# A change to a kernel

A Trainium2 kernel in raw Bass. Each change is traced through the code before it is run; then its result is given, and at the end why.

## The inputs

The reference program's inputs, by name, type and shape:

~~~text
x: float32 [8, 64, 256]
ctx_1024: float32 [8, 1601, 256]
L0_xattn_ln_gamma: float32 [256]
L0_xattn_ln_beta: float32 [256]
L0_xattn_w_q: float32 [256, 1024]
L0_xattn_w_kv: float32 [256, 2048]
L0_xattn_w_out: float32 [1024, 256]
L0_xattn_b_out: float32 [256]
L0_xattn_gate: float32 [1]
L0_attn_Wq: float32 [256, 512]
L0_attn_Wk: float32 [256, 512]
L0_attn_Wv: float32 [256, 512]
L0_attn_Wo: float32 [512, 256]
L0_attn_bo: float32 [256]
L0_ffn_W_router: float32 [256, 8]
L0_ffn_b_router: float32 [8]
L0_ffn_W1: float32 [8, 256, 1024]
L0_ffn_b1: float32 [8, 1024]
L0_ffn_W2: float32 [8, 1024, 256]
L0_ffn_b2: float32 [8, 256]
~~~

## The kernel

This version passes the check below. Parts that the changes do not touch are left out, as marked.

~~~python
from contextlib import ExitStack
import concourse.bass as bass
from concourse import mybir
# ... lines 4 to 9 stand in the diff
P = 128
B, Q, D = 8, 64, 256
S = 1601
H, DH = 16, 64
TOK = B * Q
MT = TOK // P
DT = D // P
TPB = H * Q // P
GT = 4
GW = GT * P
NG = B * TPB // GT
GPB = NG // B
SJ = (S + P - 1) // P
SL = S - (SJ - 1) * P
NSLOT = NG * SJ
CNW = 2 * D + 2
# ... lines 26 to 31 left out
PR = 4
LH, LD = 8, 64
HID = LH * LD
HP = HID // P
# ... lines 36 to 41 stand in the diff
SPREAD = CHAIN_AT[2] + CHAIN_LEN
LAST = dict(zip((2, 4, 6, 7, 8, 11, 12, 14), range(SPREAD - DRAIN, CHAIN_LEN - 1)))
W_HI_AT = SPREAD - 5
# ... lines 45 to 67 left out
def build(nc, x, ctx_n, ctx_t, gamma, beta, w_q, w_kt, w_v, w_out, b_out, gate, Wq, Wk, Wv, Wo, bo,
          W_router, b_router, W1, b1, W2, b2, out):
    with ExitStack() as es:
        def sb(name, shape, dt=F32):
            return es.enter_context(nc.sbuf_tensor(name, shape, dt))
# ... lines 73 to 78 stand in the diff
        bo_b = sb("bo_b", [P, D])
        tg = sb("tg", [P, 2])
        zero = sb("zero", [P, 1])
        mhalf = sb("mhalf", [P, 1])
        stats = sb("stats", [P, MT, 6])
        mv = sb("mv", [P, MT, 2])
        sd = sb("sd", [P, MT])
        rstd = sb("rstd", [P, MT])
        with nc.sbuf_tensor("stage_b", [P, 2, B, 2 * P], F32) as stage_b:
            pass
        with nc.sbuf_tensor("wv_sb", [P, DT, H * DH], F32) as wv_sb, \
                nc.sbuf_tensor("wout_sb", [P, TPB, D], F32) as wout_sb:
            pass
        h_hi = sb("h_hi", [P, FT, TOK], F32R)
        with nc.sbuf_tensor("wkt_sb", [P, TPB, D], F32) as wkt_sb:
            pass
        with nc.sbuf_tensor("oT", [P, TPB, TOK], F32) as oT:
            pass
        with nc.sbuf_tensor("stage_a", [P, 2, B, 2 * P], F32) as stage_a:
            pass
        h_lo = sb("h_lo", [P, FT, TOK], F32R)
# ... lines 100 to 103 left out
        b1_sb = sb("b1_sb", [P, NE, FT])
        b2_sb = sb("b2_sb", [NE, D])
        eidx = sb("eidx", [P, NE])
# ... lines 107 to 109 left out
        logit = sb("logit", [P, MT, NE])
        top = sb("top", [P, MT, 8])
        topi = sb("topi", [P, MT, 8], U32)
        topf = sb("topf", [P, MT, 2])
# ... lines 114 to 116 left out
        tw = sb("tw", [P, MT, 2])
        sel = sb("sel", [P, MT, NE])
        gw = sb("gw", [P, MT, NE])
        gwT = sb("gwT", [NE, TOK])
        score_scope = ExitStack()
        def ssb(name, shape):
            return score_scope.enter_context(nc.sbuf_tensor(name, shape, F32R))
# ... lines 124 to 129 left out
        def csb(name, shape):
            return chain_scope.enter_context(nc.sbuf_tensor(name, shape, F32))
        lw_sb = csb("lw_sb", [P, 3, DT, HID])
        ln_out = csb("ln_out", [P, 2, D])
        lnT = csb("lnT", [P, 2, DT, P])
        ke = csb("ke", [P, 2, HP, P])
        qe = csb("qe", [P, 2, HID])
# ... lines 137 to 145 stand in the diff
            pass
        lnT_hi = sb("lnT_hi", [P, DT, TOK], F32R)
        with nc.sbuf_tensor("cmax", [P, 2, GW], F32) as cmax:
            pass
        lnT_lo = sb("lnT_lo", [P, DT, TOK], F32R)
        mcol = sb("mcol", [P, GT])
        rsum = sb("rsum", [P, GT])
        with nc.sbuf_tensor("u_sb", [P, GT, D], F32) as u_sb:
            pass
        h_f = sb("h_f", [P, 2, TOK])
        with nc.sbuf_tensor("xnT", [P, DT, TOK], F32) as xnT:
# ... lines 157 to 159 left out
        def lsb(name, shape, dt=F32):
            return loop_scope.enter_context(nc.sbuf_tensor(name, shape, dt))
        cn = lsb("cn", [P, SJ, CNW], F32R)
        pro_scope = ExitStack()
        def psb(name, shape, dt=F32):
            return pro_scope.enter_context(nc.sbuf_tensor(name, shape, dt))
# ... lines 166 to 182 left out
        def tsb(name, shape, dt=F32):
            return tail.enter_context(nc.sbuf_tensor(name, shape, dt))
        w1_hi = tsb("w1_hi", [P, 2, DT, FF], F32R)
        w1_lo = tsb("w1_lo", [P, 2, DT, FF], F32R)
# ... lines 187 to 192 stand in the diff
        wps = es.enter_context(nc.psum_tensor("wps", [P, 2, 512], F32))
        trp = [sps[:, 0, :], sps[:, 1, :]]
        up, wp = wps[:, 0, :], wps[:, 1, :]
# ... lines 196 to 224 left out
        scores_ok = sem("scores_ok")
# ... lines 226 to 231 left out
        mbc_ok = sem("mbc_ok")
# ... lines 233 to 246 left out
        chain_dve = [sem(f"chain_dve{m}") for m in range(MT)]
# ... lines 248 to 251 left out
        b2_added = sem("b2_added")
        w1_in = [sem(f"w1_in{i}") for i in range(2)]
        w2_in = [sem(f"w2_in{i}") for i in range(2)]
        whi_ok = sem("whi_ok")
        w_ready = sem("w_ready")
        h_ok = sem("h_ok")
        hf_ok = sem("hf_ok")
        hh_ok = sem("hh_ok")
        hl_ok = sem("hl_ok")
        y_ok = sem("y_ok")
# ... lines 262 to 267 stand in the diff
        def fixed(v):
            return isinstance(v, int) and v <= 0
        def wait(eng, s, v):
            if not fixed(v):
                eng.wait_ge(s, v)
# ... lines 273 to 280 left out
        def w_quarter(s, part):
            if part < DT:
# ... lines 283 to 288 stand in the diff
            return (slice(0, (MT - 1) * P), slice((MT - 1) * P, TOK))[p]
        def small_h(f):
            return slice((f % (FT // 2)) * P, (f % (FT // 2) + 1) * P)
# ... lines 292 to 297 left out
        def hbank(f):
            return [trp[0], trp[1], up, wp][f % 4]
# ... lines 300 to 327 left out
        def _(sp):
# ... lines 329 to 367 left out
            def qk_stored():
                for i in range(STAGED):
                    sp.wait_ge(qk_out[i], 16 * (TPB // STAGED))
            def load_weights():
                sp.dma_start(wv_sb[:], w_v.rearrange("(t p) n -> p t n", p=P)).then_inc(tw_in, 16)
                sp.dma_start(wout_sb[:], w_out.rearrange("(t p) n -> p t n", p=P)).then_inc(tw_in, 16)
                sp.dma_start(wo_sb[:], Wo.rearrange("(t p) n -> p t n", p=P)).then_inc(tw_in, 16)
                sp.dma_start(wr_sb[:], W_router.rearrange("(t p) n -> p t n", p=P)).then_inc(tw_in, 16)
                sp.dma_start(br_b[:], b_router.partition_broadcast(P)).then_inc(tw_in, 16)
                sp.dma_start(bout_b[:], b_out.partition_broadcast(P)).then_inc(tw_in, 16)
                sp.dma_start(bo_b[:], bo.partition_broadcast(P)).then_inc(tw_in, 16)
# ... lines 379 to 389 stand in the diff
            for i in range(1, NPASS - 1):
                load_pass(i, 1)
            load_pass(NPASS - 1, NPASS - 1)
            sp.wait_ge(scores_ok, NSLOT)
# ... lines 394 to 410 stand in the diff
        def _(pool):
            steps = [0]
            def link(ins):
                steps[0] += 1
                ins.then_inc(pool_step, 1)
                pool.wait_ge(pool_step, steps[0])
# ... lines 417 to 422 stand in the diff
                last = pool.memset(cn[:, j, D:D + 2].bitcast(F32), 1.0)
            last.then_inc(ones_ok, 1)
            pool.iota(eidx[:], pattern=[[1, NE]], base=0, channel_multiplier=0,
                      allow_small_or_imprecise_dtypes=True).then_inc(eidx_ok, 1)
            def split(src, hi, lo, hi_count, done):
# ... lines 428 to 430 left out
                pool.tensor_tensor(hi, src, z.broadcast_to(tuple(src.shape)), ALU.add).then_inc(split_hi, 1)
                pool.wait_ge(split_hi, hi_count + 1)
                pool.tensor_tensor(lo, src, hi.bitcast(F32), ALU.subtract).then_inc(done, 1)
# ... lines 434 to 445 left out
                split_pass(i, 1)
            split_pass(NPASS - 1, NPASS - 1)
# ... lines 448 to 469 stand in the diff
            act.activation(sd[:], mv[:, :, 1], ACT.Sqrt).then_inc(sd_ok, 1)
            def q_high(t):
                act.wait_ge(pro_q, t + 1)
                act.activation(qT_hi[:, t, :], q_bank(t), ACT.Copy, scale=float(DH) ** -0.5).then_inc(pro_qh, 1)
# ... lines 474 to 538 left out
            def chain(m, o):
                r, bank = m % 2, chain_bank(m)
# ... lines 541 to 559 left out
                elif o == 7:
                    after_pe("QT")
                    act.activation(lqT[:, r, :, :].rearrange("p t q -> p (t q)"), bank,
                                   ACT.Copy).then_inc(chain_act[m], 1)
                elif o == 10:
                    after_pe("OT")
                    act.activation(lo_T[:, r, :, :].rearrange("p t q -> p (t q)"), bank,
                                   ACT.Copy).then_inc(chain_act[m], 1)
                elif o == 13:
# ... lines 569 to 572 left out
                    act.activation(lnT_hi[:, :, m * P:(m + 1) * P], ps, ACT.Copy).then_inc(chain_act[m], 1)
                    act.activation(lnT[:, r, :, :], ps, ACT.Copy).then_inc(chain_act[m], 1)
# ... lines 575 to 584 stand in the diff
                act.wait_ge(h_ok, p * FT + (f + 1))
                wait(act, hl_ok, p * FT + (f - 1))
                act.activation(h_f[:, f % 2, c], hbank(f)[:, c], ACT.Relu, bias=b1_ap(i, s, f)).then_inc(hf_ok, 1)
            act.wait_ge(tw_in, 16 * NTW)
            act.activation(tg[:, 1:2], tg[:, 0:1], ACT.Tanh).then_inc(tanh_ok, 1)
            for k in range(NSLOT, SPREAD):
                for m in chains_in(k, 1):
                    chain(m, k - CHAIN_AT[m])
                if k < DRAIN:
                    slot(0, k, k)
# ... lines 595 to 608 stand in the diff
                if f % (FT // 2) == 0:
                    act.wait_ge(h_ok, FT + (x + 1) * (FT // 2))
# ... lines 611 to 627 stand in the diff
            def step(ins):
                steps[0] += 1
# ... lines 630 to 637 left out
            dve.tensor_scalar(mv[:, :, 1], mv[:, :, 1], 1.0 + EPS, EPS + EPS * EPS, ALU.mult, ALU.add).then_inc(var_ok, 1)
# ... lines 639 to 744 left out
            def chain(m, o):
                r, bank = m % 2, chain_bank(m)
                x_m = x_sb[:, m, :]
# ... lines 748 to 751 left out
                def after(name):
                    dve.wait_ge(chain_dve[m], DVE_NO[name])
                def done(ins):
                    ins.then_inc(chain_dve[m], 1)
                def norm_stats(x_step, a, b):
                    after(x_step)
                    done(dve.bn_stats(stats[:, m, :], x_m))
                    after(a)
                    done(dve.bn_aggr(mv[:, m, :], stats[:, m, :]))
                    after(b)
# ... lines 762 to 769 stand in the diff
                    done(dve.tensor_reduce(lmax[:, m, w, :], heads(bank), AX.X, ALU.max))
                    after(a)
                    done(dve.tensor_tensor(heads(buf), heads(bank),
# ... lines 773 to 813 left out
                elif o == 13:
                    after_act("lnT2")
                    cols = slice(m * P, (m + 1) * P)
                    if m == 0:
                        dve.wait_ge(mbc_ok, NG)
                    done(dve.tensor_tensor(lnT_lo[:, :, cols], bank[:, 0:D].rearrange("p (t q) -> p t q", q=P),
                                           lnT_hi[:, :, cols].bitcast(F32), ALU.subtract))
                elif o == 14:
# ... lines 822 to 824 left out
                    done(dve.max(top[:, m, :], logit[:, m, :]))
                    after("top")
                    done(dve.tensor_tensor(tdiff[:, m:m + 1], top[:, m, 1:2], top[:, m, 0:1], ALU.subtract))
# ... lines 828 to 833 stand in the diff
                    after("1+e")
                    done(dve.reciprocal(tw[:, m, 0:1], tsum[:, m:m + 1]))
                    after("w0")
                    done(dve.tensor_tensor(tw[:, m, 1:2], tw[:, m, 0:1], texp[:, m:m + 1], ALU.mult))
                    after("w1")
                    done(dve.tensor_scalar(gw[:, m, :], eidx[:], topf[:, m, 0:1], tw[:, m, 0:1],
                                           ALU.is_equal, ALU.mult))
                    done(dve.tensor_scalar(sel[:, m, :], eidx[:], topf[:, m, 1:2], tw[:, m, 1:2],
# ... lines 842 to 847 stand in the diff
                if isinstance(i, int):
                    return gw[:, m, i * 2 + s:i * 2 + s + 1]
                return gw[:].rearrange("p m e -> p (m e)")[:, bass.ds(i * 2 + (m * NE + s), 1)]
            def split_h(p, f):
                c = h_cols(p)
                dve.wait_ge(hf_ok, p * FT + (f + 1))
                wait(dve, y_ok, p * FT + (f + 1 - FT))
                dve.tensor_copy(h_hi[:, f, c], h_f[:, f % 2, c]).then_inc(hh_ok, 1)
                dve.wait_ge(hh_ok, p * FT + (f + 1))
                dve.tensor_tensor(h_lo[:, f, c], h_f[:, f % 2, c], h_hi[:, f, c].bitcast(F32),
                                  ALU.subtract).then_inc(hl_ok, 1)
            def add_y(i, s, p, last=False):
                for m in tiles(p):
                    dve.wait_ge(y_ok, p * FT + (m + 1) * FT // MT if last else (p + 1) * FT)
                    dve.scalar_tensor_tensor(out=x_sb[:, m, :], in0=scp[:, m, 0:D], scalar=gate_ap(i, s, m),
                                             in1=x_sb[:, m, :], op0=ALU.mult, op1=ALU.add).then_inc(y_stage, 1)
                    dve.wait_ge(y_stage, tile_no(p, m) + 1)
                    dve.scalar_tensor_tensor(out=x_sb[:, m, :], in0=scp[:, m, D:2 * D], scalar=gate_ap(i, s, m),
                                             in1=x_sb[:, m, :], op0=ALU.mult, op1=ALU.add).then_inc(yc_ok, 1)
            for k in range(NSLOT, SPREAD):
                for m in chains_in(k, 1):
                    chain(m, k - CHAIN_AT[m])
                if k < DRAIN:
# ... lines 871 to 881 stand in the diff
                src = h_f[:, x, :].rearrange("p (f q) -> p f q", q=P)
                dve.tensor_copy(h_hi[:, fs, c], src).then_inc(hh_ok, FT // 2)
                dve.wait_ge(hh_ok, FT + (x + 1) * (FT // 2))
                dve.tensor_tensor(h_lo[:, fs, c], src, h_hi[:, fs, c].bitcast(F32),
                                  ALU.subtract).then_inc(hl_ok, FT // 2)
            chain(MT - 1, 15)
            dve.wait_ge(gates_pe, 1)
            dve.tensor_copy(gwT[:], hbank(3)[0:NE, :]).then_inc(gwT_ok, 1)
            add_y(0, 0, 0)
            dve.wait_ge(gates_pe, 2)
            dve.wait_ge(yc_ok, MT - 1)
            for x in range(2):
                dve.tensor_tensor(x_sb[:, 2 * x:2 * x + 2, :], x_sb[:, 2 * x:2 * x + 2, :],
# ... lines 895 to 910 stand in the diff
            for m in range(MT):
                pe.wait_ge(xn_ok, m + 1)
# ... lines 913 to 967 left out
            def times_context(i, u):
# ... lines 969 to 972 left out
                for t in range(GT):
# ... lines 974 to 979 left out
                    hi, lo = pt_hi[0:rows(j), r, cols], pt_lo[0:rows(j), r, cols]
# ... lines 981 to 1045 left out
            def chain(m, o):
# ... lines 1047 to 1052 left out
                def done(ins):
                    ins.then_inc(chain_pe[m], 1)
# ... lines 1055 to 1097 left out
                elif o in (8, 9):
# ... lines 1099 to 1104 left out
                    for t in range(HP):
                        for hr in head_rows:
                            h = slice(t * P + hr.start, t * P + hr.stop)
                            n0 = (b * HP + t) * LD
# ... lines 1109 to 1119 left out
                elif o == 11:
                    after_act("lo_T")
                    for t in range(HP):
                        ins = pe.matmul(bank[:, 0:D], lo_T[:, r, t, :], wo_sb[:, t, :],
                                        start=t == 0, stop=t == HP - 1)
                    done(ins)
# ... lines 1126 to 1132 stand in the diff
                    after_dve("lnT_lo")
                    for dt in range(DT):
                        ins = pe.matmul(bank[:, 0:NE], lnT[:, r, dt, :], wr_sb[:, dt, :],
                                        start=dt == 0, stop=dt == DT - 1)
                    done(ins)
            def h_tile(s, p, f, e):
                if f == 0:
                    pe.wait_ge(w_ready, e * 4 + DT)
                if isinstance(p, int) and p == 0:
                    if f == 0:
                        for m in tiles(0):
                            pe.wait_ge(chain_dve[m], DVE_NO["logit"])
                wait(pe, hf_ok, p * FT + (f - 3))
                c, n = h_cols(p), 0
                for dt in range(DT):
                    for w, v in ((w1_hi, lnT_hi), (w1_hi, lnT_lo), (w1_lo, lnT_hi)):
                        ins = pe.matmul(hbank(f)[:, c], w[:, s, dt, f * P:(f + 1) * P], v[:, dt, c],
                                        start=n == 0, stop=n == 5)
                        n += 1
                ins.then_inc(h_ok, 1)
            def y_tile(s, p, f, e):
                if f == 0:
                    pe.wait_ge(w_ready, (e + 1) * 4)
                pe.wait_ge(hl_ok, p * FT + (f + 1))
                for m in tiles(p):
                    if f == 0 and not (isinstance(p, int) and p < 2):
                        wait(pe, yc_ok, tile_no(p, m) - (MT - 1))
                    ms = slice(m * P, (m + 1) * P)
                    pe.matmul(scp[:, m, :], h_hi[:, f, ms], w2_sp[:, s, f, :], start=f == 0, stop=False)
# ... lines 1162 to 1172 stand in the diff
                if k < DRAIN:
                    slot(0, k, k)
                for m in chains_in(k, 0):
                    chain(m, k - CHAIN_AT[m])
            for n in range(2 * FT):
# ... lines 1178 to 1186 stand in the diff
                c, n = h_cols(1), 0
                for dt in range(DT):
                    for w, v in ((w1_hi, lnT_hi), (w1_hi, lnT_lo), (w1_lo, lnT_hi)):
                        ins = pe.matmul(hbank(f // (FT // 2))[:, small_h(f)], w[:, 0, dt, f * P:(f + 1) * P],
                                        v[:, dt, c], start=n == 0, stop=n == 5)
# ... lines 1192 to 1197 stand in the diff
            pe.wait_ge(chain_dve[MT - 1], DVE_NO["gw"])
# ... lines 1199 to 1241 stand in the diff
    from concourse.bass_utils import run_bass_kernel_spmd
    a = {k: np.asarray(v) for k, v in inputs.items()}
    inner = H * DH
# ... lines 1245 to 1273 left out
~~~

## The check

Each version is built for the chip and then run in the instruction-level simulator with its race detector on. The run must end, and the outputs must be finite and agree with the reference within bounds. A version can fail by a data race, a semaphore race, a deadlock, NaN or inf, wrong values, a read of memory that it has not written, or a refusal by the build. The simulator fills memory that was never written with NaN and refuses most reads of bytes that still belong to an earlier tile. The race detector takes semaphore waits and drains, with what follows from them, as order. Queue order serves between TensorE's matmuls and transposes, except in the row-tile case below; on another engine it does not order a compute instruction's write after an earlier compute instruction's read, whatever the distance. It also counts as data races, when nothing orders them, two engines on one PSUM bank and 32-partition quadrant, reads included; two matmuls from different row tiles of one tiling mode into one bank and quadrant; and two Pool instructions in which different Q7 cores both read or both write the same 16 partitions, the cores being counted from each operand's start partition. A wait on an engine's compute instruction covers its earlier compute instructions. Most reads of SBUF or PSUM bytes last written under another tensor's name are refused, padding included.

## Change 1, to the kernel above

~~~diff
--- before.py
+++ after.py
@@ -4,6 +4,7 @@
 F32 = mybir.dt.float32
 F32R = mybir.dt.float32r
 U32 = mybir.dt.uint32
+I32 = mybir.dt.int32
 ALU = mybir.AluOpType
 ACT = mybir.ActivationFunctionType
 AX = mybir.AxisListType
@@ -36,6 +37,12 @@
 NE, FF = 8, 1024
 FT = FF // P
 EPS = 1e-5
+TK = 2 * P
+NOV = 3
+NZ = NE - 1 + NOV
+NU = NZ + 1
+ROWS = NE * TOK
+ZERO_AT = 2 * SJ + 3
 DRAIN = (NG + 1) * SJ + V_O + 1
 CHAIN_AT = [NSLOT, NSLOT + 5, NSLOT + 15, DRAIN]
 CHAIN_LEN = 16
@@ -73,6 +80,9 @@
         def sem(name):
             return es.enter_context(nc.semaphore(name))
         qk_dram = nc.dram_tensor("qk_scratch", (B * TPB, P, DT * P), F32, kind="Internal").ap()
+        xg_dram = nc.dram_tensor("xg_scratch", (ROWS, D), F32, kind="Internal").ap()
+        yg_dram = nc.dram_tensor("yg_scratch", (ROWS, D), F32, kind="Internal").ap()
+        zrow = sb("zrow", [P, P])
         x_sb = sb("x_sb", [P, MT, D])
         ident = sb("ident", [P, P])
         bout_b = sb("bout_b", [P, D])
@@ -137,9 +147,19 @@
         kn = csb("kn", [P, 2, HID])
         v_sb = csb("v_sb", [P, 2, HID])
         cbd = csb("cbd", [P, 2, 2, HP, LD])
+        xln = csb("xln", [P, MT, D])
+        before_it = csb("before_it", [P, P])
+        all_ones = csb("all_ones", [P, P])
         lqT = ke
         lo_T = qe[:].rearrange("p r (t q) -> p r t q", q=P)
         chain_scope.close()
+        sparse_scope = ExitStack()
+        def zsb(name, shape, dt=F32):
+            return sparse_scope.enter_context(nc.sbuf_tensor(name, shape, dt))
+        xg_sb = zsb("xg_sb", [P, 2, 2, D])
+        ybuf = zsb("ybuf", [P, 2, 2, D])
+        ytok = zsb("ytok", [P, MT, 2, D])
+        sparse_scope.close()
         for n, size in enumerate((DT * S, DT * S, 2 * DT * GW, 2 * DT * GW)):
             sb(f"score_place{n}", [P, size])
         with nc.sbuf_tensor("raw", [P, RR, DT, P], F32) as raw:
@@ -187,6 +207,23 @@
         w2_sp = tsb("w2_sp", [P, 2, FT, 2 * D], F32R)
         w1_raw = tsb("w1_raw", [P, 2, DT, FF])
         w2_raw = tsb("w2_raw", [P, 2, FT, D])
+        tsb("under_p", [P, (SJ * CNW + 2 * SJ * GW + 2 * GW + 2 * PR * GW) - (6 * DT * FF + 6 * FT * D)])
+        onehot = tsb("onehot", [P, MT, 2, NE])
+        cnt = tsb("cnt", [P, MT, NE])
+        pos = tsb("pos", [P, MT, NE])
+        both = tsb("both", [P, MT, 2, NE])
+        slotf = tsb("slotf", [P, MT, 2])
+        slot_i = tsb("slot_i", [P, MT, 2], I32)
+        tw2 = tsb("tw2", [P, MT, 2])
+        tri = tsb("tri", [P, NE, NE])
+        trio = tsb("trio", [P, NE, NE])
+        counted = tsb("counted", [P, NE, NE])
+        overe = tsb("overe", [P, NE])
+        overi = tsb("overi", [P, NE])
+        pick = tsb("pick", [P, NOV, NE])
+        unit_f = tsb("unit_f", [P, NOV])
+        unit_i = tsb("unit_i", [P, NOV], I32)
+        b1_over = tsb("b1_over", [P, NOV, FT])
         tail.close()
         sps = es.enter_context(nc.psum_tensor("sps", [P, 2, 512], F32))
         scp = es.enter_context(nc.psum_tensor("scp", [P, GT, 512], F32))
@@ -262,6 +299,23 @@
         y_stage = sem("y_stage")
         yc_ok = sem("yc_ok")
         stored = sem("stored")
+        zero_ok = sem("zero_ok")
+        zeroed = sem("zeroed")
+        mats_ok = sem("mats_ok")
+        rank_ok = sem("rank_ok")
+        route = sem("route")
+        scattered = sem("scattered")
+        over_ok = sem("over_ok")
+        b1_in = sem("b1_in")
+        xg_in = [sem(f"xg_in{i}") for i in range(2)]
+        xt_pe = sem("xt_pe")
+        xt_hi_ok = sem("xt_hi_ok")
+        xt_lo_ok = sem("xt_lo_ok")
+        ya_ok = sem("ya_ok")
+        yb_ok = sem("yb_ok")
+        yg_out = [sem(f"yg_out{i}") for i in range(2)]
+        gathered = [sem(f"gathered{m}") for m in range(MT)]
+        add_ok = sem("add_ok")
         head_rows = (slice(0, Q), slice(Q, P))
         def chains_in(k, odd):
             return [m for m in range(odd, MT, 2) if 0 <= k - CHAIN_AT[m] < CHAIN_LEN]
@@ -283,6 +337,14 @@
                 return w1_raw[:, s, part, :], w1_hi[:, s, part, :], w1_lo[:, s, part, :]
             fs = slice((part - DT) * FT // 2, (part - DT + 1) * FT // 2)
             return w2_raw[:, s, fs, :], w2_sp[:, s, fs, 0:D], w2_sp[:, s, fs, D:2 * D]
+        xT_hi = lnT_hi[:].rearrange("p t (r q) -> p r t q", r=2)
+        xT_lo = lnT_lo[:].rearrange("p t (r q) -> p r t q", r=2)
+        def unit_done(w):
+            return 16 if w == 0 else 16 + FT * w
+        def low_count(w):
+            return 4 * (w + 1)
+        def b1_unit(w, f):
+            return b1_sb[:, w, f:f + 1] if w < NE else b1_over[:, w - NE, f:f + 1]
         def h_cols(p):
             if not isinstance(p, int) or p >= 2:
                 return slice(0, TOK)
@@ -379,11 +441,21 @@
                 sp.dma_start(tg[:, 0:1], gate.partition_broadcast(P)).then_inc(tw_in, 16)
                 sp.dma_start(b1_sb[:], b1).then_inc(tw_in, 16)
                 sp.dma_start(b2_sb[:], b2).then_inc(tw_in, 16)
+            def clear_rows():
+                sp.wait_ge(zero_ok, 1)
+                for dst in (xg_dram, yg_dram):
+                    n = ROWS // P
+                    v = dst.rearrange("(n p) d -> p n d", p=P)
+                    for h in range(DT):
+                        sp.dma_start(v[:, :, h * P:(h + 1) * P],
+                                     zrow[:].unsqueeze(1).broadcast_to((P, n, P))).then_inc(zeroed, 16)
             def load_pass(i, of):
                 for u in range(PASS):
                     if of == 0 and u == SJ:
                         qk_stored()
                         load_weights()
+                    if of == 0 and u == ZERO_AT:
+                        clear_rows()
                     for job in slot_jobs(of * PASS + u):
                         load_job(shift(job, -of), i)
             load_pass(0, 0)
@@ -394,17 +466,53 @@
             for i, w in ((1, Wk), (0, Wq), (2, Wv)):
                 sp.dma_start(lw_sb[:, i, :, :], w.rearrange("(t p) n -> p t n", p=P)).then_inc(lw_in, 16)
             sp.wait_ge(pv_ok, NSLOT)
-            def load_expert(e, i, s):
-                wait(sp, w_ready, (i * 2 + s - 1) * 4)
-                sp.dma_start(w1_raw[:, s, :, :], W1[e].rearrange("(t p) n -> p t n", p=P)).then_inc(w1_in[s], 16)
-                sp.dma_start(w2_raw[:, s, :, :], W2[e].rearrange("(t p) n -> p t n", p=P)).then_inc(w2_in[s], 16)
-            load_expert(0, 0, 0)
-            load_expert(1, 0, 1)
-            for i in range(1, NE // 2):
-                load_expert(i * 2, i, 0)
-                load_expert(i * 2 + 1, i, 1)
+            over_e = []
+            def rows_of(z):
+                if z < NE - 1:
+                    r0 = (z + 1) * TOK
+                else:
+                    r0 = over_e[z - (NE - 1)] * TOK + TK
+                return bass.ds(r0, TK)
+            def load_unit(w):
+                s = w % 2
+                if w >= 2:
+                    sp.wait_ge(w_ready, low_count(w - 2))
+                if w == NE:
+                    sp.wait_ge(over_ok, OVER_NO["unit"])
+                    for i in range(NOV):
+                        over_e.append(sp.value_load(unit_i[0:1, i:i + 1], min_val=0, max_val=NE - 1))
+                        sp.dma_start(b1_over[:, i, :], b1[:, bass.ds(over_e[i], 1), :]).then_inc(b1_in, 16)
+                e = bass.ds(w if w < NE else over_e[w - NE], 1)
+                sp.dma_start(w1_raw[:, s, :, :],
+                             W1[e, :, :].rearrange("o (t p) n -> p (o t) n", p=P)).then_inc(w1_in[s], 16)
+                sp.dma_start(w2_raw[:, s, :, :],
+                             W2[e, :, :].rearrange("o (t p) n -> p (o t) n", p=P)).then_inc(w2_in[s], 16)
+            def load_x(z):
+                if z == 0:
+                    sp.wait_ge(scattered, 16 * 2 * MT)
+                if z >= 2:
+                    sp.wait_ge(xt_pe, z - 1)
+                sp.dma_start(xg_sb[:, z % 2, :, :],
+                             xg_dram[rows_of(z), :].rearrange("(a p) d -> p a d", p=P)).then_inc(xg_in[z % 2], 16)
+            def store_y(z):
+                sp.wait_ge(yb_ok, z + 1)
+                if z >= NE:
+                    sp.wait_ge(yg_out[(z - 1) % 2], 16 * ((z - 1) // 2 + 1))
+                sp.dma_start(yg_dram[rows_of(z), :].rearrange("(a p) d -> p a d", p=P),
+                             ybuf[:, z % 2, :, :]).then_inc(yg_out[z % 2], 16)
+            load_unit(0)
+            load_unit(1)
+            load_unit(2)
+            load_x(0)
+            load_x(1)
+            for z in range(NZ):
+                if z + 3 < NU:
+                    load_unit(z + 3)
+                if z + 2 < NZ:
+                    load_x(z + 2)
+                store_y(z)
             for m in range(MT):
-                sp.wait_ge(yc_ok, (NE - 1) * MT + m + 1)
+                sp.wait_ge(add_ok, 2 * (m + 1))
                 sp.dma_start(out[P * m:P * (m + 1), :], x_sb[:, m, :]).then_inc(stored, 16)
             sp.wait_ge(stored, 16 * MT)
         @block.gpsimd
@@ -417,6 +525,7 @@
             link(pool.memset(ident[:], 0.0))
             link(pool.memset(zero[:], 0.0))
             link(pool.memset(mhalf[:], -0.5))
+            pool.memset(zrow[:], 0.0).then_inc(zero_ok, 1)
             pool.affine_select(out=ident[:], in_=ident[:], compare_op=ALU.not_equal, fill=1.0, base=0,
                                pattern=[[-1, P]], channel_multiplier=1).then_inc(ident_ok, 1)
             for j in range(SJ):
@@ -448,22 +557,50 @@
             def chain_rstd(m, which):
                 pool.wait_ge(chain_dve[m], DVE_NO[("eps1", "eps2")[which - 1]])
                 pool.tensor_tensor(rstd[:, m:m + 1], mv[:, m, 1:2], mhalf[:], ALU.pow).then_inc(chain_pool[m], 1)
-            def low_weights(i, s, part):
-                raw_w, hi, lo = w_quarter(s, part)
-                pool.wait_ge(whi_ok, (i * 2 + s) * 4 + part + 1)
+            def low_weights(w, part):
+                raw_w, hi, lo = w_quarter(w % 2, part)
+                pool.wait_ge(whi_ok, w * 4 + part + 1)
                 pool.tensor_tensor(lo, raw_w, hi.bitcast(F32), ALU.subtract).then_inc(w_ready, 1)
+            def scatter(m):
+                if m == 0:
+                    pool.wait_ge(zeroed, 16 * 2 * DT)
+                pool.wait_ge(route, ROUTE_NO["slot_b" if m == MT - 1 else "slot_a"])
+                pool.wait_ge(chain_dve[m], DVE_NO["ln2"])
+                for j in range(2):
+                    pool.indirect_dma_start(
+                        xg_dram, bass.IndirectOffsetOnAxis(slot_i[:, m, j:j + 1], 0),
+                        xln[:, m, :], None).then_inc(scattered, 16)
+            def gather(m):
+                for j in range(2):
+                    pool.indirect_dma_start(
+                        ytok[:, m, j, :], None, yg_dram,
+                        bass.IndirectOffsetOnAxis(slot_i[:, m, j:j + 1], 0)).then_inc(gathered[m], 16)
+            pool.wait_ge(scores_ok, NSLOT)
+            link(pool.memset(all_ones[:], 1.0))
+            pool.affine_select(out=before_it[:], in_=all_ones[:], compare_op=ALU.is_gt, fill=0.0, base=0,
+                               pattern=[[1, P]], channel_multiplier=-1).then_inc(mats_ok, 1)
             for m, which in ((0, 1), (1, 1), (0, 2), (2, 1), (1, 2), (3, 1), (2, 2)):
                 chain_rstd(m, which)
+            pool.wait_ge(mbc_ok, NG)
+            pool.iota(trio[:], pattern=[[1, NE], [-1, NE]], base=1, channel_multiplier=0,
+                      allow_small_or_imprecise_dtypes=True).then_inc(mats_ok, 1)
             for part in range(4):
-                low_weights(0, 0, part)
-            low_weights(0, 1, 0)
+                low_weights(0, part)
+            low_weights(1, 0)
             chain_rstd(3, 2)
-            for part in range(1, 4):
-                low_weights(0, 1, part)
-            for i in range(1, NE // 2):
-                for s in range(2):
-                    for part in range(4):
-                        low_weights(i, s, part)
+            for m in range(MT - 1):
+                scatter(m)
+            low_weights(1, 1)
+            scatter(MT - 1)
+            for part in range(2, 4):
+                low_weights(1, part)
+            for w in range(2, NU):
+                for part in range(4):
+                    low_weights(w, part)
+            for i in range(2):
+                pool.wait_ge(yg_out[i], 16 * (NZ // 2))
+            for m in range(MT):
+                gather(m)
         @block.scalar
         def _(act):
             act.wait_ge(var_ok, 1)
@@ -575,10 +712,12 @@
                 elif o == 15:
                     after_dve("diff")
                     act.activation(texp[:, m:m + 1], tdiff[:, m:m + 1], ACT.Exp).then_inc(chain_act[m], 1)
-            def high_weights(i, s, part):
+            def high_weights(w, part):
+                s = w % 2
                 raw_w, hi, _ = w_quarter(s, part)
-                act.wait_ge(w1_in[s] if part < DT else w2_in[s], 16 * (i + 1))
-                wait(act, y_ok, (i * 2 + s) * FT if not (isinstance(i, int) and i == 0) else 0)
+                act.wait_ge(w1_in[s] if part < DT else w2_in[s], 16 * (w // 2 + 1))
+                if w >= 2:
+                    act.wait_ge(y_ok, unit_done(w - 2))
                 act.activation(hi, raw_w, ACT.Copy).then_inc(whi_ok, 1)
             def relu(i, s, p, f):
                 c = h_cols(p)
@@ -595,14 +734,14 @@
                 for m in chains_in(k, 0):
                     chain(m, k - CHAIN_AT[m])
                 if k - W_HI_AT in range(4):
-                    high_weights(0, 0, k - W_HI_AT)
+                    high_weights(0, k - W_HI_AT)
             for n in range(2 * FT):
                 if n < FT:
                     relu(0, 0, 0, n)
                 if n in LAST:
                     chain(MT - 1, LAST[n])
                 if n % 4 == 2:
-                    high_weights(0, 1, n // 4)
+                    high_weights(1, n // 4)
             chain(MT - 1, 15)
             for f in range(FT):
                 x = f // (FT // 2)
@@ -611,17 +750,34 @@
                     act.wait_ge(hl_ok, FT)
                 act.activation(h_f[:, x, small_h(f)], hbank(x)[:, small_h(f)], ACT.Relu,
                                bias=b1_ap(0, 0, f)).then_inc(hf_ok, 1)
-            def experts(i, s, nxt):
+            def take_xt(z):
+                act.wait_ge(xt_pe, z + 1)
+                act.wait_ge(h_ok, FT * max(2, z + 1))
+                act.activation(xT_hi[:, z % 2, :, :], scp[:, 2 * (z % 2), :].rearrange("p (t q) -> p t q", t=DT),
+                               ACT.Copy).then_inc(xt_hi_ok, 1)
+            def take_y(z):
+                act.wait_ge(y_ok, unit_done(z + 1))
+                if z >= 2:
+                    act.wait_ge(yg_out[z % 2], 16 * (z // 2))
+                b0 = 2 * (z % 2)
+                act.activation(ybuf[:, z % 2, :, :], scp[:, b0:b0 + 2, 0:D], ACT.Copy).then_inc(ya_ok, 1)
+            def relu_z(z, f):
+                p = z + 2
+                act.wait_ge(h_ok, p * FT + (f + 1))
+                act.wait_ge(hl_ok, p * FT + (f - 1))
+                act.activation(h_f[:, f % 2, 0:TK], hbank(f)[:, 0:TK], ACT.Relu,
+                               bias=b1_unit(z + 1, f)).then_inc(hf_ok, 1)
+            take_xt(0)
+            for z in range(NZ):
+                if z == NE - 1:
+                    act.wait_ge(b1_in, 16 * NOV)
                 for f in range(FT):
-                    relu(i, s, i * 2 + (s + 1), f)
-                    if f % 2 and nxt:
-                        high_weights(*nxt, f // 2)
-            experts(0, 1, (1, 0))
-            for i in range(1, NE // 2 - 1):
-                experts(i, 0, (i, 1))
-                experts(i, 1, (i + 1, 0))
-            experts(NE // 2 - 1, 0, (NE // 2 - 1, 1))
-            experts(NE // 2 - 1, 1, None)
+                    relu_z(z, f)
+                    if f % 2 and z + 2 < NU:
+                        high_weights(z + 2, f // 2)
+                if z + 1 < NZ:
+                    take_xt(z + 1)
+                take_y(z)
         @block.vector
         def _(dve):
             steps = [0]
@@ -762,8 +918,8 @@
                     done(dve.tensor_scalar(mv[:, m, 1:2], mv[:, m, 1:2], EPS, None, ALU.add))
                 def normalised(which):
                     dve.wait_ge(chain_pool[m], which)
-                    done(dve.tensor_scalar(ln_out[:, r, :], x_m, mv[:, m, 0:1], rstd[:, m:m + 1],
-                                           ALU.subtract, ALU.mult))
+                    dst = ln_out[:, r, :] if which == 1 else xln[:, m, :]
+                    done(dve.tensor_scalar(dst, x_m, mv[:, m, 0:1], rstd[:, m:m + 1], ALU.subtract, ALU.mult))
                 def heads(ap):
                     return ap.rearrange("p (b n) -> p b n", n=LD)
                 def minus_row_max(w, buf, a):
@@ -828,6 +984,11 @@
                     done(dve.max_index(topi[:, m, :], top[:, m, :], logit[:, m, :]))
                     after("index")
                     done(dve.tensor_copy(topf[:, m, :], topi[:, m, 0:2]))
+                    after("topf")
+                    for j in range(2):
+                        done(dve.tensor_scalar(onehot[:, m, j, :], eidx[:], topf[:, m, j:j + 1], None, ALU.is_equal))
+                    after("oh1")
+                    done(dve.tensor_tensor(cnt[:, m, :], onehot[:, m, 0, :], onehot[:, m, 1, :], ALU.add))
                 elif o == 15:
                     after_act("exp_diff")
                     done(dve.tensor_scalar(tsum[:, m:m + 1], texp[:, m:m + 1], 1.0, None, ALU.add))
@@ -842,6 +1003,8 @@
                                            ALU.is_equal, ALU.mult))
                     after("sel")
                     done(dve.tensor_tensor(gw[:, m, :], gw[:, m, :], sel[:, m, :], ALU.add))
+                    done(dve.scalar_tensor_tensor(out=tw2[:, m, :], in0=topf[:, m, :], scalar=0.0, in1=tw[:, m, :],
+                                                  op0=ALU.is_gt, op1=ALU.mult))
             dve.wait_ge(tanh_ok, 1)
             dve.wait_ge(eidx_ok, 1)
             def gate_ap(i, s, m):
@@ -871,11 +1034,50 @@
                     slot(0, k, k)
                 for m in chains_in(k, 0):
                     chain(m, k - CHAIN_AT[m])
+            def routes(m0, m1, x):
+                def after(name):
+                    dve.wait_ge(route, ROUTE_NO[f"{name}_{x}"])
+                n = m1 - m0
+                bank = (scp[:, 0, :] if m0 == 0 else hbank(2))[:, 0:n * NE].rearrange("p (m e) -> p m e", e=NE)
+                dve.wait_ge(rank_ok, 1 if m0 == 0 else 2)
+                dve.scalar_tensor_tensor(out=pos[:, m0:m1, :], in0=eidx[:].unsqueeze(1).broadcast_to((P, n, NE)),
+                                         scalar=float(TOK), in1=bank, op0=ALU.mult, op1=ALU.add).then_inc(route, 1)
+                after("pos")
+                dve.tensor_tensor(both[:, m0:m1, :, :], onehot[:, m0:m1, :, :],
+                                  pos[:, m0:m1, :].unsqueeze(2).broadcast_to((P, n, 2, NE)), ALU.mult).then_inc(route, 1)
+                after("both")
+                dve.tensor_reduce(slotf[:, m0:m1, :], both[:, m0:m1, :, :], AX.X, ALU.add).then_inc(route, 1)
+                after("sum")
+                dve.tensor_copy(slot_i[:, m0:m1, :], slotf[:, m0:m1, :]).then_inc(route, 1)
             for n in range(2 * FT):
                 if n < FT:
                     split_h(0, n)
                 if n in LAST:
                     chain(MT - 1, LAST[n])
+                if n == 5:
+                    routes(0, MT - 1, "a")
+            routes(MT - 1, MT, "b")
+            def over_done(ins):
+                ins.then_inc(over_ok, 1)
+            def after_over(name):
+                dve.wait_ge(over_ok, OVER_NO[name])
+            dve.wait_ge(mats_ok, 2)
+            over_done(dve.tensor_scalar(tri[:], trio[:], 0.0, None, ALU.is_gt))
+            over_done(dve.scalar_tensor_tensor(out=overe[:], in0=hbank(2)[:, NE:2 * NE], scalar=float(TK), in1=eidx[:],
+                                               op0=ALU.is_gt, op1=ALU.mult))
+            after_over("overe")
+            over_done(dve.scalar_tensor_tensor(out=counted[:], in0=overe[:].unsqueeze(1).broadcast_to((P, NE, NE)),
+                                               scalar=0.0, in1=tri[:], op0=ALU.is_gt, op1=ALU.mult))
+            after_over("counted")
+            over_done(dve.tensor_reduce(overi[:], counted[:], AX.X, ALU.add))
+            after_over("overi")
+            for i in range(NOV):
+                over_done(dve.scalar_tensor_tensor(out=pick[:, i, :], in0=overi[:], scalar=float(i + 1), in1=overe[:],
+                                                   op0=ALU.is_equal, op1=ALU.mult))
+            after_over("pick2")
+            over_done(dve.tensor_reduce(unit_f[:], pick[:], AX.X, ALU.add))
+            after_over("unitf")
+            over_done(dve.tensor_copy(unit_i[:], unit_f[:]))
             for x in range(2):
                 dve.wait_ge(hf_ok, FT + (x + 1) * (FT // 2))
                 fs, c = slice(x * (FT // 2), (x + 1) * (FT // 2)), h_cols(1)
@@ -895,16 +1097,38 @@
                                   hbank(2 + x).rearrange("p (m d) -> p m d", d=D), ALU.add).then_inc(b2_added, 1)
             dve.wait_ge(b2_added, 2)
             add_y(0, 0, 1)
-            def expert(i, s):
+            def split_z(z, f):
+                p = z + 2
+                dve.wait_ge(hf_ok, p * FT + (f + 1))
+                dve.wait_ge(y_ok, p * FT + (f + 1 - FT))
+                dve.tensor_copy(h_hi[:, f, 0:TK], h_f[:, f % 2, 0:TK]).then_inc(hh_ok, 1)
+                dve.wait_ge(hh_ok, p * FT + (f + 1))
+                dve.tensor_tensor(h_lo[:, f, 0:TK], h_f[:, f % 2, 0:TK], h_hi[:, f, 0:TK].bitcast(F32),
+                                  ALU.subtract).then_inc(hl_ok, 1)
+            def xt_low(z):
+                dve.wait_ge(xt_hi_ok, z + 1)
+                dve.tensor_tensor(xT_lo[:, z % 2, :, :], scp[:, 2 * (z % 2), :].rearrange("p (t q) -> p t q", t=DT),
+                                  xT_hi[:, z % 2, :, :].bitcast(F32), ALU.subtract).then_inc(xt_lo_ok, 1)
+            def finish_y(z):
+                b0 = 2 * (z % 2)
+                dve.wait_ge(ya_ok, z + 1)
+                dve.tensor_tensor(ybuf[:, z % 2, :, :], ybuf[:, z % 2, :, :], scp[:, b0:b0 + 2, D:2 * D],
+                                  ALU.add).then_inc(yb_ok, 1)
+            xt_low(0)
+            for z in range(NZ):
                 for f in range(FT):
-                    split_h(i * 2 + (s + 1), f)
-                add_y(i, s, i * 2 + (s + 1), isinstance(i, int) and i * 2 + s == NE - 1)
-            expert(0, 1)
-            for i in range(1, NE // 2 - 1):
-                expert(i, 0)
-                expert(i, 1)
-            expert(NE // 2 - 1, 0)
-            expert(NE // 2 - 1, 1)
+                    split_z(z, f)
+                if z + 1 < NZ:
+                    xt_low(z + 1)
+                finish_y(z)
+            dve.wait_ge(yc_ok, MT)
+            for m in range(MT):
+                dve.wait_ge(gathered[m], 32)
+                for j in range(2):
+                    if j == 1:
+                        dve.wait_ge(add_ok, 2 * m + 1)
+                    dve.scalar_tensor_tensor(out=x_sb[:, m, :], in0=ytok[:, m, j, :], scalar=tw2[:, m, j:j + 1],
+                                             in1=x_sb[:, m, :], op0=ALU.mult, op1=ALU.add).then_inc(add_ok, 1)
         @block.tensor
         def _(pe):
             pe.wait_ge(ident_ok, 1)
@@ -1126,7 +1350,7 @@
                 elif o == 13:
                     after_dve("ln2")
                     for dt in range(DT):
-                        ins = pe.transpose(bank[:, dt * P:(dt + 1) * P], ln_out[:, r, dt * P:(dt + 1) * P], ident[:])
+                        ins = pe.transpose(bank[:, dt * P:(dt + 1) * P], xln[:, m, dt * P:(dt + 1) * P], ident[:])
                     done(ins)
                 elif o == 14:
                     after_act("lnT2")
@@ -1162,11 +1386,23 @@
                     ins = pe.matmul(scp[:, m, 0:D], h_lo[:, f, ms], w2_sp[:, s, f, 0:D],
                                     start=False, stop=f == FT - 1)
                 ins.then_inc(y_ok, 1)
-            def expert(i, s):
-                for f in range(FT):
-                    h_tile(s, i * 2 + (s + 1), f, i * 2 + s)
-                for f in range(FT):
-                    y_tile(s, i * 2 + (s + 1), f, i * 2 + s)
+            def rank(m):
+                bank = scp[:, 0, m * NE:(m + 1) * NE] if m < MT - 1 else hbank(2)[:, 0:NE]
+                for before in range(m):
+                    pe.matmul(bank, all_ones[:], cnt[:, before, :], start=before == 0, stop=False)
+                return pe.matmul(bank, before_it[:], cnt[:, m, :], start=m == 0, stop=True)
+            def first_ranks():
+                pe.wait_ge(mats_ok, 1)
+                for m in range(MT - 1):
+                    pe.wait_ge(chain_dve[m], DVE_NO["cnt"])
+                    ins = rank(m)
+                ins.then_inc(rank_ok, 1)
+            def last_rank():
+                pe.wait_ge(chain_dve[MT - 1], DVE_NO["cnt"])
+                rank(MT - 1)
+                for m in range(MT):
+                    ins = pe.matmul(hbank(2)[:, NE:2 * NE], all_ones[:], cnt[:, m, :], start=m == 0, stop=m == MT - 1)
+                ins.then_inc(rank_ok, 1)
             for k in range(NSLOT, SPREAD):
                 for m in chains_in(k, 1):
                     chain(m, k - CHAIN_AT[m])
@@ -1178,9 +1414,13 @@
                 if n < FT:
                     h_tile(0, 0, n, 0)
                 else:
+                    if n == FT:
+                        pe.wait_ge(route, ROUTE_NO["pos_a"])
                     y_tile(0, 0, n - FT, 0)
                 if n in LAST:
                     chain(MT - 1, LAST[n])
+                if n == 2:
+                    first_ranks()
             pe.wait_ge(hf_ok, FT)
             pe.wait_ge(chain_dve[MT - 1], DVE_NO["lnT_lo"])
             for f in range(FT):
@@ -1192,6 +1432,8 @@
                         n += 1
                 if f % (FT // 2) == FT // 2 - 1:
                     ins.then_inc(h_ok, FT // 2)
+                if f == FT // 2 - 1:
+                    last_rank()
             pe.wait_ge(chain_dve[MT - 1], DVE_NO["logit"])
             for f in range(FT):
                 y_tile(0, 1, f, 0)
@@ -1199,43 +1441,69 @@
             for m in range(MT):
                 ins = pe.transpose(hbank(3)[0:NE, m * P:(m + 1) * P], gw[:, m, :], ident[:])
             ins.then_inc(gates_pe, 1)
-            pe.wait_ge(hf_ok, 2 * FT)
-            h_tile(1, 2, 0, 1)
+            pe.wait_ge(over_ok, OVER_NO["overe"])
+            pe.wait_ge(route, ROUTE_NO["pos_b"])
             pe.wait_ge(gwT_ok, 1)
             for m in range(MT):
                 ins = pe.matmul(hbank(2 + m // 2)[:, m % 2 * D:(m % 2 + 1) * D], gwT[:, m * P:(m + 1) * P], b2_sb[:],
                                 start=True, stop=True)
             ins.then_inc(gates_pe, 1)
-            h_tile(1, 2, 1, 1)
-            pe.wait_ge(b2_added, 2)
-            for f in range(2, FT):
-                h_tile(1, 2, f, 1)
-            for f in range(FT):
-                y_tile(1, 2, f, 1)
-            for i in range(1, NE // 2 - 1):
-                expert(i, 0)
-                expert(i, 1)
-            expert(NE // 2 - 1, 0)
-            for f in range(FT):
-                h_tile(1, NE, f, NE - 1)
-            pe.wait_ge(w_ready, NE * 4)
-            for m in range(MT):
-                pe.wait_ge(yc_ok, (NE - 1) * MT + m - (MT - 1))
-                ms = slice(m * P, (m + 1) * P)
+            def transpose_x(z):
+                pe.wait_ge(xg_in[z % 2], 16 * (z // 2 + 1))
+                if z < 2:
+                    pe.wait_ge(yc_ok, 2 * (z + 1))
+                else:
+                    pe.wait_ge(yb_ok, z - 1)
+                for dt in range(DT):
+                    for a in range(2):
+                        n0 = (dt * 2 + a) * P
+                        ins = pe.transpose(scp[:, 2 * (z % 2), n0:n0 + P],
+                                           xg_sb[:, z % 2, a, dt * P:(dt + 1) * P], ident[:])
+                ins.then_inc(xt_pe, 1)
+            def h_z(z, f):
+                if f == 0:
+                    pe.wait_ge(w_ready, low_count(z) + DT)
+                    pe.wait_ge(xt_lo_ok, z + 1)
+                pe.wait_ge(hf_ok, (z + 2) * FT + (f - 3))
+                n = 0
+                for dt in range(DT):
+                    for w, v in ((w1_hi, xT_hi), (w1_hi, xT_lo), (w1_lo, xT_hi)):
+                        ins = pe.matmul(hbank(f)[:, 0:TK], w[:, (z + 1) % 2, dt, f * P:(f + 1) * P],
+                                        v[:, z % 2, dt, :], start=n == 0, stop=n == 5)
+                        n += 1
+                ins.then_inc(h_ok, 1)
+            def y_z(z, f):
+                if f == 0:
+                    pe.wait_ge(w_ready, low_count(z + 1))
+                pe.wait_ge(hl_ok, (z + 2) * FT + (f + 1))
+                s = (z + 1) % 2
+                for a in range(2):
+                    b = 2 * (z % 2) + a
+                    ms = slice(a * P, (a + 1) * P)
+                    pe.matmul(scp[:, b, :], h_hi[:, f, ms], w2_sp[:, s, f, :], start=f == 0, stop=False)
+                    ins = pe.matmul(scp[:, b, 0:D], h_lo[:, f, ms], w2_sp[:, s, f, 0:D],
+                                    start=False, stop=f == FT - 1)
+                ins.then_inc(y_ok, 1)
+            pe.wait_ge(hf_ok, 2 * FT)
+            transpose_x(0)
+            for z in range(NZ):
                 for f in range(FT):
-                    if m == 0:
-                        pe.wait_ge(hl_ok, NE * FT + f + 1)
-                    pe.matmul(scp[:, m, :], h_hi[:, f, ms], w2_sp[:, 1, f, :], start=f == 0, stop=False)
-                    ins = pe.matmul(scp[:, m, 0:D], h_lo[:, f, ms], w2_sp[:, 1, f, 0:D],
-                                    start=False, stop=f == FT - 1)
-                ins.then_inc(y_ok, FT // MT)
+                    if z == 0 and f == 2:
+                        pe.wait_ge(b2_added, 2)
+                    h_z(z, f)
+                if z + 1 < NZ:
+                    transpose_x(z + 1)
+                for f in range(FT):
+                    y_z(z, f)
 NTW = 10
 def number(names):
     return {name: n + 1 for n, name in enumerate(names.split())}
 PE_NO = number("O T1 K Q V KT QT C0 C1 OT Y T2 R")
 ACT_NO = number("lnT exp_k exp_q v kn lqT lo_T lnT_hi lnT2 exp_diff")
 DVE_NO = number("o+b x1 stats1 aggr1 eps1 ln1 kmax ksub qmax qsub ksum krec kmul qsum qrec qmul cbd "
-                "y+b x2 stats2 aggr2 eps2 ln2 lnT_lo logit top diff index topf 1+e w0 w1 gw0 sel gw")
+                "y+b x2 stats2 aggr2 eps2 ln2 lnT_lo logit top diff index topf oh0 oh1 cnt 1+e w0 w1 gw0 sel gw tw2")
+ROUTE_NO = number("pos_a both_a sum_a slot_a pos_b both_b sum_b slot_b")
+OVER_NO = number("tri overe counted overi pick0 pick1 pick2 unitf unit")
 def kernel(**inputs):
     import numpy as np
     import concourse.bacc as bacc
~~~

### Trace

1. Hunks in order.
   - Constants: I32, TK=256, NOV=3, NZ=10, NU=11, ROWS=4096, ZERO_AT=29.
   - Two DRAM scratches and `zrow`. Chain scope gains `xln`, `before_it`, `all_ones`. `xg_sb`, `ybuf`, `ytok` overlay the chain bytes. Tail scope gains `under_p` and the routing tensors.
   - New semaphores and unit helpers.
   - SP: clearing, dynamic weight and row loads, stores.
   - Pool: constants, scatter, `low_weights(w, part)`, gather.
   - ACT: `take_xt`, `relu_z`, `take_y`.
   - DVE: ranks to slots, overflow choice, `split_z`, `finish_y`, final adds.
   - PE: ranks in `scp` bank 0 and `hbank(2)`, `transpose_x`, `h_z`, `y_z`.
   - Numbering strings.

2. Space of the overlays. The `score_place` tensors hold 2·3202+2·2048 = 10500 floats, 42000 bytes. Printed chain tensors: 12288+2048+2048+4096·5 = 36864. With `xln` 4096 and two of 512 the sum is 41984, which fits. The sparse tensors take 4096+4096+8192 = 16384, exactly over `lw_sb`, `ln_out` and `lnT`, and below `xln`. `under_p` is 25114-24576 = 538 floats, positive. New tail tensors total 478 floats. The whole total cannot be formed.

3. Overlay order. `all_ones` is written after `pool.wait_ge(scores_ok, NSLOT)`, the guard SP uses before `lw_sb`. `xg_sb` is filled after `scattered` reaches 128; the last scatter waits for chain 3's "ln2", after the projections have read `lw_sb`. `ytok` over `lnT` is written after both `yg_out` reach 80, long after the logits. The routing tensors lie above the probability ring. The first, `onehot` of chain 0, follows that chain's `dve.wait_ge(mbc_ok, NG)`, and Pool waits likewise before `trio`. What lies there before is left out.

4. Clearing. Each destination is [128, 32, 128] and the source is broadcast to the same shape; four DMAs give 64. `scatter(0)` waits 16·2·DT = 64, the full count. Is `u == ZERO_AT` reached? It needs PASS above 29, and that line is left out, so it stays a residual risk.

5. Ranks. `before_it` keeps 1 where q-p > 0, so the matmul counts earlier partitions, and `all_ones` adds earlier tiles. `pos` adds 512·e, so the slot is at most 4095. `first_ranks` at n=2 waits for "cnt" of chains 0 to 2. DVE reads bank 0 at n=5, and PE overwrites it at n=8 only after "pos_a". DVE's n=5 needs PE's results only up to n=5, so no cycle forms. `last_rank` writes `hbank(2)` after `pe.wait_ge(hf_ok, FT)`, while the small tiles use banks 0 and 1. The next writer waits for "overe" and "pos_b". The second start in that bank clears bits of a finished group only, harmless by the Trainium skill's PSUM page.

6. Overflow. `overe` is e where the count exceeds 256. 1024 assignments allow at most three such experts. `tri` is j ≤ i, and `pick` selects the first, second and third. OVER_NO gives tri 1, overe 2, counted 3, overi 4, picks 5-7, unitf 8, unit 9, matching nine increments. `after_over("overe")` covers `tri` too. Expert 0 stays dense: its `tw2` is zero and its gathered rows are finite.

7. Unused overflow units all name expert 0, rows 256-511. Can stores z=7, 8, 9 collide? z=8 waits `yg_out[1]` at 64, met by z=1,3,5,7; z=9 waits `yg_out[0]` at 80, met by 0,2,4,6,8. Hence 7, 8, 9 are serial. Stores 0-6 cover only first halves of experts 1-7.

8. DMA semaphore sharing. Is store z issued while z-2 is in flight? `take_y(z)` waits `yg_out[z % 2]` at 16·(z//2), and the store follows through `yb_ok`. `load_x(z)` waits `xt_pe` z-1, whose transpose waited for the previous load. `load_unit(w)` waits w_ready 4(w-1), covering both readers of the raw slot. The DMA page's partial-count hazard is closed in all three.

9. Unit loop, z=0. `transpose_x(0)` waits yc_ok 2, freeing banks 0 and 1. `take_xt(0)` waits h_ok 16, so `lnT_hi` is unread. `h_z` waits w_ready 6, then hf_ok 13, with 16 already seen. At f=2 `b2_added` frees banks 2 and 3. `relu_z` f=0 needs hl_ok 15, which steps of four make 16. `split_z` waits y_ok 9+f. `y_z` waits w_ready 8.
   Middle, z=4: `transpose_x` waits yb_ok 3, so `finish_y(2)` is past. `take_xt` waits h_ok 40 = 16+8·3, and `take_y` y_ok 56. Last, z=9: unit 10, w_ready 42 then 44, y_ok 96. All agree with the increments.

10. Cycles across queues. SP iteration z issues unit z+3 (needs w_ready of z+1) and rows z+2 before waiting for yb_ok z+1. ACT wants unit z+2 in loop z; SP issued it in iteration z-1. PE's transpose z+1 in loop z uses rows from iteration z-1. `over_e` is filled in iteration 5, by `load_unit(8)`, before `load_x(7)`. Pool's scatters precede low parts 1 to 3 of unit 1, and ACT needs none of those to reach chain step 15. Nothing closes a loop.

11. PSUM sharing. ACT `take_y(z)` and DVE `finish_y(z)` are ordered by `ya_ok`. `xt_low` follows `xt_hi_ok` in the opposite bank pair. PE in `y_z(z)` overwrites the transpose bank only after `xt_lo_ok`. No pair of engines meets on one bank.

12. Tail. Gathers wait 80 on each `yg_out`; DVE waits 32 per tile, both DMAs of it. `tw2` was written by DVE long before; later waits on DVE's own instructions such as `b2_added` cover it. `out` stores wait `add_ok` 2(m+1). `yc_ok` ends at 4, the value waited for.

13. Operand legality. Pool never touches PSUM, and the indirect DMAs are issued from Pool. The load `b1_over[:, i, :]` from `b1[:, bass.ds(over_e[i], 1), :]` pairs [128, 8] with [128, 1, 8]. The element counts match, and the Trainium skill does not say whether the unit dimension matters to the builder. `both` uses three free dims with a zero step, three dims per operand.

14. Weighing. No fault was followed to failure. Left open are PASS against 29, the total space, the shape of the `b1_over` load, and how indirect writes are tracked. The riskiest new access is the repeated overflow store into expert 0's upper rows, closed by `sp.wait_ge(yg_out[(z - 1) % 2], 16 * ((z - 1) // 2 + 1))`. The forecast is a pass.

Verdict before the run: it passes the check (chance of passing: 75 in 100).

### Result

The version passed the check. It also gave the right result on a Trainium2 chip.

## Why change 1 passed

A near version failed with a data race:

~~~text
RaceCondition: Single-core race (core 0)
WRITE(yg_scratch) without proper synchronization with prior op WRITE(yg_scratch) that updates yg_out1 to 64, but this WRITE only waited on yg_out1 >= 48. Both are SDMA packets (numbered per (queue, engine) ring, over the whole run, in the order their producers registered them): prior is packets on HWDGE queue of SP (qSPDynamicHW) engines 0,1,2,3,4,5,6,7,8,9,10,11,12,13,14,15 (#339 on engine 0); current is packets on HWDGE queue of SP (qSPDynamicHW) engines 0,1,2,3,4,5,6,7,8,9,10,11,12,13,14,15 (#340 on engine 0): same ring (engine 0), but no packet from #339 up to (not including) #340 carries  [cut]
[cut]
~~~

From that version to this one:

~~~diff
--- before.py
+++ after.py
@@ -444,5 +444,6 @@
             def clear_rows():
                 sp.wait_ge(zero_ok, 1)
-                for dst, n in ((xg_dram, ROWS // P), (yg_dram[0:TOK, :], TOK // P)):
+                for dst in (xg_dram, yg_dram):
+                    n = ROWS // P
                     v = dst.rearrange("(n p) d -> p n d", p=P)
                     for h in range(DT):
@@ -496,4 +497,6 @@
             def store_y(z):
                 sp.wait_ge(yb_ok, z + 1)
+                if z >= NE:
+                    sp.wait_ge(yg_out[(z - 1) % 2], 16 * ((z - 1) // 2 + 1))
                 sp.dma_start(yg_dram[rows_of(z), :].rearrange("(a p) d -> p a d", p=P),
                              ybuf[:, z % 2, :, :]).then_inc(yg_out[z % 2], 16)
~~~

The place most easily broken is the overflow store. `rows_of(z)` for z = 7, 8, 9 takes its row from `over_e`, and a pick that matches no expert gives 0, so unused units all name rows 256 to 511 of `yg_dram`. Two stores of those rows must be ordered.

The near version had no wait between them beyond `yb_ok`. Its message fits z = 7 and z = 8: stores 1, 3, 5, 7 bring `yg_out1` to 64, while store 8 inherits only the wait of `take_y(7)`, 16·(7//2) = 48. The message does not name the units; the counts do. The DMA page says that even DMAs on one queue are not ordered in their writes, and that the completion semaphore is the order.

Here `sp.wait_ge(yg_out[(z - 1) % 2], 16 * ((z - 1) // 2 + 1))` makes z = 8 wait for 64 on `yg_out[1]` and z = 9 for 80 on `yg_out[0]`. Stores 0 to 6 write the first 256 rows of experts 1 to 7, which no overflow store touches. The rule comes from the skill page and the message. The run on the chip gave the right result as well.

The trace in hindsight. Step 7 decided it: it found the shared rows and counted 64 and 80 correctly.

Step 10 has one false statement: "Pool's scatters precede low parts 1 to 3 of unit 1". `low_weights(1, 1)` stands before `scatter(MT - 1)`; only parts 2 and 3 follow all scatters. The absence of a cycle survives.

Step 3's place "above the probability ring" and step 4's reach of `ZERO_AT` rested on left-out lines. The pass settles that the build accepts the total space and the [128, 8] against [128, 1, 8] load, and that the checker accepts the indirect writes.

To carry over. When DMA stores take their rows from run-time indices, check whether two units can name the same rows, as unused overflow units do here, and find the completion wait that orders each such pair, since the same queue does not.
